# Tensor-engine order of attention spreading, projection, key and score work in the main unit loop, and two-operation scaling in the GpSimd split of the attention weights

A Trainium2 kernel in raw Bass, reviewed for correctness before it was run.

## The reference

~~~python
import numpy as np
import jax
import jax.numpy as jnp
def _softmax(x, axis=-1):
    return jax.nn.softmax(x, axis=axis)
def _gelu(x):
    return jax.nn.gelu(x, approximate=True)
def _silu(x):
    return jax.nn.silu(x)
def _sigmoid(x):
    return jax.nn.sigmoid(x)
def _layernorm(x, axis=-1, eps=1e-05):
    m = jnp.mean(x, axis=axis, keepdims=True)
    v = jnp.var(x, axis=axis, keepdims=True)
    return (x - m) / jnp.sqrt(v + eps)
def _scatter_add(tgt, idx, src, axis=0):
    return tgt.at[idx].add(src)
def _segment_sum(src, seg, n):
    return jax.ops.segment_sum(src, seg, n)
kernel_name = 'mk_rec_standalone_d1_rec_r8_1fd4c3'
def setup_inputs(seed: int=0):
    np.random.seed(seed)
    _w = jnp.asarray
    def _rec_inputs():
        import jax
        import jax.numpy as jnp
        _rk = jax.random.key(seed)
        r_candidate_features = -0.000928989 + 1.00043 * jax.random.normal(jax.random.fold_in(_rk, 1), (512, 128), jnp.float32)
        r_history_features = -7.74141e-05 + 0.99993 * jax.random.normal(jax.random.fold_in(_rk, 2), (512, 200, 128), jnp.float32)
        r_history_length = jax.random.randint(jax.random.fold_in(_rk, 3), (512,), 1, 201, jnp.int32)
        return (r_candidate_features, r_history_features, r_history_length)
    r_candidate_features, r_history_features, r_history_length = _rec_inputs()
    def _L0_rec_setup():
        import jax, jax.numpy as jnp
        import numpy as np
        B, S, F, E, A = (1024, 200, 128, 64, 64)
        H1, H2, H3 = (128, 64, 32)
        EPS = 1e-05
        def _bn(x, g, be, m, v):
            return (x - m) * jax.lax.rsqrt(v + EPS) * g + be
        key = jax.random.key(seed)
        ks = jax.random.split(key, 24)
        w = lambda k, shape: jax.random.normal(k, shape, dtype=jnp.float32) * 0.05
        inp = {'candidate_features': jax.random.normal(ks[0], (B, F), dtype=jnp.float32), 'history_features': jax.random.normal(ks[1], (B, S, F), dtype=jnp.float32), 'history_length': jax.random.randint(ks[2], (B,), 1, S + 1, dtype=jnp.int32), 'Wi': w(ks[3], (F, E)), 'bi': jnp.zeros((E,), jnp.float32), 'Wq': w(ks[4], (E, A)), 'Wk': w(ks[5], (E, A)), 'Wv': w(ks[6], (A,)), 'W1': w(ks[7], (3 * E, H1)), 'b1': jnp.zeros((H1,), jnp.float32), 'g1': jnp.ones((H1,), jnp.float32), 'be1': jnp.zeros((H1,), jnp.float32), 'm1': w(ks[8], (H1,)), 'v1': jax.random.uniform(ks[9], (H1,), jnp.float32, 0.5, 1.5), 'W2': w(ks[10], (H1, H2)), 'b2': jnp.zeros((H2,), jnp.float32), 'g2': jnp.ones((H2,), jnp.float32), 'be2': jnp.zeros((H2,), jnp.float32), 'm2': w(ks[11], (H2,)), 'v2': jax.random.uniform(ks[12], (H2,), jnp.float32, 0.5, 1.5), 'W3': w(ks[13], (H2, H3)), 'b3': jnp.zeros((H3,), jnp.float32), 'g3': jnp.ones((H3,), jnp.float32), 'be3': jnp.zeros((H3,), jnp.float32), 'm3': w(ks[14], (H3,)), 'v3': jax.random.uniform(ks[15], (H3,), jnp.float32, 0.5, 1.5), 'Wo': w(ks[16], (H3, 1)), 'bo': jnp.zeros((1,), jnp.float32)}
        return inp
    _L0_rec_all = _L0_rec_setup()
    _L0_rec_in = {k: v for k, v in _L0_rec_all.items() if k in ('Wi', 'bi', 'Wq', 'Wk', 'Wv', 'W1', 'b1', 'g1', 'be1', 'm1', 'v1', 'W2', 'b2', 'g2', 'be2', 'm2', 'v2', 'W3', 'b3', 'g3', 'be3', 'm3', 'v3', 'Wo', 'bo')}
    del _L0_rec_all
    return {'r_candidate_features': r_candidate_features, 'r_history_features': r_history_features, 'r_history_length': r_history_length, 'L0_rec_Wi': _L0_rec_in['Wi'], 'L0_rec_bi': _L0_rec_in['bi'], 'L0_rec_Wq': _L0_rec_in['Wq'], 'L0_rec_Wk': _L0_rec_in['Wk'], 'L0_rec_Wv': _L0_rec_in['Wv'], 'L0_rec_W1': _L0_rec_in['W1'], 'L0_rec_b1': _L0_rec_in['b1'], 'L0_rec_g1': _L0_rec_in['g1'], 'L0_rec_be1': _L0_rec_in['be1'], 'L0_rec_m1': _L0_rec_in['m1'], 'L0_rec_v1': _L0_rec_in['v1'], 'L0_rec_W2': _L0_rec_in['W2'], 'L0_rec_b2': _L0_rec_in['b2'], 'L0_rec_g2': _L0_rec_in['g2'], 'L0_rec_be2': _L0_rec_in['be2'], 'L0_rec_m2': _L0_rec_in['m2'], 'L0_rec_v2': _L0_rec_in['v2'], 'L0_rec_W3': _L0_rec_in['W3'], 'L0_rec_b3': _L0_rec_in['b3'], 'L0_rec_g3': _L0_rec_in['g3'], 'L0_rec_be3': _L0_rec_in['be3'], 'L0_rec_m3': _L0_rec_in['m3'], 'L0_rec_v3': _L0_rec_in['v3'], 'L0_rec_Wo': _L0_rec_in['Wo'], 'L0_rec_bo': _L0_rec_in['bo']}
def reference(r_candidate_features, r_history_features, r_history_length, L0_rec_Wi, L0_rec_bi, L0_rec_Wq, L0_rec_Wk, L0_rec_Wv, L0_rec_W1, L0_rec_b1, L0_rec_g1, L0_rec_be1, L0_rec_m1, L0_rec_v1, L0_rec_W2, L0_rec_b2, L0_rec_g2, L0_rec_be2, L0_rec_m2, L0_rec_v2, L0_rec_W3, L0_rec_b3, L0_rec_g3, L0_rec_be3, L0_rec_m3, L0_rec_v3, L0_rec_Wo, L0_rec_bo):
    import jax
    import jax.numpy as jnp
    def _L0_rec_ref(candidate_features, history_features, history_length, Wi, bi, Wq, Wk, Wv, W1, b1, g1, be1, m1, v1, W2, b2, g2, be2, m2, v2, W3, b3, g3, be3, m3, v3, Wo, bo):
        import jax, jax.numpy as jnp
        import numpy as np
        B, S, F, E, A = (1024, 200, 128, 64, 64)
        H1, H2, H3 = (128, 64, 32)
        EPS = 1e-05
        def _bn(x, g, be, m, v):
            return (x - m) * jax.lax.rsqrt(v + EPS) * g + be
        cand = candidate_features @ Wi + bi
        hist = history_features @ Wi + bi
        qh = cand @ Wq
        kh = hist @ Wk
        hidden = jax.nn.relu(qh[:, None, :] + kh)
        scores = hidden @ Wv
        seq = jnp.arange(hist.shape[1])
        mask = seq[None, :] < history_length[:, None]
        scores = jnp.where(mask, scores, -1000000000.0)
        attn = jax.nn.softmax(scores, axis=1)
        interest = jnp.einsum('bs,bse->be', attn, hist)
        lens = history_length[:, None].astype(hist.dtype)
        avg = jnp.sum(hist * mask[:, :, None], axis=1) / lens
        x = jnp.concatenate([interest, cand, avg], axis=1)
        x = jax.nn.relu(_bn(x @ W1 + b1, g1, be1, m1, v1))
        x = jax.nn.relu(_bn(x @ W2 + b2, g2, be2, m2, v2))
        x = jax.nn.relu(_bn(x @ W3 + b3, g3, be3, m3, v3))
        logits = x @ Wo + bo
        return jax.nn.sigmoid(logits)[:, 0]
    y = _L0_rec_ref(r_candidate_features, r_history_features, r_history_length, L0_rec_Wi, L0_rec_bi, L0_rec_Wq, L0_rec_Wk, L0_rec_Wv, L0_rec_W1, L0_rec_b1, L0_rec_g1, L0_rec_be1, L0_rec_m1, L0_rec_v1, L0_rec_W2, L0_rec_b2, L0_rec_g2, L0_rec_be2, L0_rec_m2, L0_rec_v2, L0_rec_W3, L0_rec_b3, L0_rec_g3, L0_rec_be3, L0_rec_m3, L0_rec_v3, L0_rec_Wo, L0_rec_bo)
    return y
_drawn_inputs = setup_inputs
def setup_inputs(seed=0):
    import zlib
    import numpy as np
    out = dict(_drawn_inputs(seed))
    spreads = {'L0_rec_bi': (0.0, 0.8),
     'L0_rec_b1': (0.0, 2.0),
     'L0_rec_g1': (1.0, 0.6),
     'L0_rec_be1': (0.0, 0.8),
     'L0_rec_b2': (0.0, 2.0),
     'L0_rec_g2': (1.0, 0.6),
     'L0_rec_be2': (0.0, 2.0),
     'L0_rec_b3': (0.0, 2.0),
     'L0_rec_g3': (1.0, 0.6),
     'L0_rec_be3': (0.0, 2.0)}
    factors = {'r_candidate_features': 8.0,
     'r_history_features': 8.0,
     'L0_rec_Wi': 8.0,
     'L0_rec_Wq': 8.0,
     'L0_rec_Wk': 8.0,
     'L0_rec_Wv': 8.0,
     'L0_rec_W1': 8.0,
     'L0_rec_m1': 37.767,
     'L0_rec_v1': 8.0,
     'L0_rec_W2': 8.0,
     'L0_rec_m2': 64.0,
     'L0_rec_v2': 8.0,
     'L0_rec_W3': 8.0,
     'L0_rec_m3': 64.0,
     'L0_rec_v3': 8.0,
     'L0_rec_Wo': 3.724}
    for name, (base, spread) in spreads.items():
        noise = np.random.default_rng([zlib.crc32(name.encode()), seed]).standard_normal(out[name].shape)
        drawn = base * np.exp(spread * noise) if base else spread * noise
        out[name] = jnp.asarray(drawn.astype(out[name].dtype))
    for name, factor in factors.items():
        out[name] = (out[name] * factor).astype(out[name].dtype)
    return out
~~~

## The kernel before

This version passed the check below.

~~~python
from contextlib import ExitStack
import concourse.bass as bass
from concourse import mybir
F32 = mybir.dt.float32
BF16 = mybir.dt.bfloat16
I32 = mybir.dt.int32
ALU = mybir.AluOpType
ACT = mybir.ActivationFunctionType
USERS, SEQ, FEAT, EMB = 512, 200, 128, 64
HID1, HID2, HID3 = 128, 64, 32
BN_EPS = 1e-05
MASKED = -1e30
HALF = USERS // 2
QUADS = HALF // 2
QCOLS = 2 * SEQ
UNITS = QUADS // 2
SB_QUADS = 8
SB_UNITS = SB_QUADS // 2
SB_PAIRS = 2 * SB_QUADS
SUPERBLOCKS = QUADS // SB_QUADS
LAST = SUPERBLOCKS - 1
LOAD_SLOTS = 6
KEPT_SLOTS = 20
HID_SLOTS = 2 * SB_QUADS
DELAY = 9
SCORE_AT = SB_UNITS + 1
MAX_AT = SCORE_AT + 1
WARMUPS = 8
COPIES = 3
TILE_ROWS = 8
MLP_PARTS = (slice(0, HALF - SB_PAIRS), slice(HALF - SB_PAIRS, HALF))
FREE_AT = LAST * SB_QUADS
PARAM_COLS = {}
_at = 0
for _name, _width in (("wi", EMB), ("wiT", FEAT), ("wk2", 2 * EMB), ("wq2", 2 * EMB), ("bi", 1), ("wv", 1),
                      ("keep1", 1), ("keep2", 1), ("w1", 3 * HID1), ("w2", HID2), ("w3", HID3), ("wo", 1),
                      ("bo", 1), ("b", 3), ("g", 3), ("be", 3), ("m", 3), ("v", 3)):
    PARAM_COLS[_name] = (_at, _width)
    _at += _width
PARAMS = _at
EARLY = PARAM_COLS["w1"][0]
def build(nc, hist_dram, cand_dram, params_dram, lens_dram, out_dram):
    with ExitStack() as ctx:
        def sb(name, shape, dt=F32):
            return ctx.enter_context(nc.sbuf_tensor(name, shape, dt))
        def psum(name, shape):
            return ctx.enter_context(nc.psum_tensor(name, shape, F32))
        def sem(name):
            return ctx.enter_context(nc.semaphore(name))
        params = sb("params", [128, PARAMS])
        def param(name, rows=slice(0, 128)):
            at, width = PARAM_COLS[name]
            return params[rows, at:at + width]
        def key_weights(h):
            at = PARAM_COLS["wk2"][0]
            return params[64 * h:64 * h + 64, at:at + EMB]
        history = sb("history", [128, LOAD_SLOTS, 2, 4, SEQ])
        candT = sb("candT", [128, 2, QUADS, 2])
        warmup = sb("warmup", [128, QCOLS], BF16)
        lens_raw = sb("lens_raw", [128, HALF + SUPERBLOCKS], I32)
        lens = sb("lens", [128, HALF + SUPERBLOCKS])
        pair_len = lens[:, 0:HALF]
        row_len = lens[:, HALF:HALF + SUPERBLOCKS]
        folded = sb("folded", [128, EMB])
        wv_rows = sb("wv_rows", [128, 4, 32])
        cand = sb("cand", [128, HALF])
        query_bias = sb("query_bias", [128, 1])
        query = sb("query", [128, HALF])
        item = sb("item", [128, SEQ])
        spread = sb("spread", [128, SB_PAIRS, 2, EMB], BF16)
        hidden = sb("hidden", [128, HID_SLOTS, 2, SEQ])
        kept = sb("kept", [128, KEPT_SLOTS, 2, SEQ])
        scratch = sb("scratch", [128, 2, 2, SEQ])
        mask_bias = sb("mask_bias", [128, 2, SEQ])
        scores = sb("scores", [128, 2, SEQ])
        neg_max = sb("neg_max", [128, 2])
        weights = sb("weights", [128, 2, SEQ])
        weight_sum = sb("weight_sum", [128, 2])
        inv_sum = sb("inv_sum", [128, 2])
        part_a = sb("part_a", [128, SEQ], BF16)
        part_b = sb("part_b", [128, SEQ], BF16)
        attn = sb("attn", [128, SEQ])
        rest = sb("rest", [128, SEQ])
        parts = sb("parts", [128, 2, SEQ], BF16)
        hist_sum = sb("hist_sum", [128, HALF])
        attended = sb("attended", [128, HALF])
        interest = sb("interest", [128, HALF])
        average = sb("average", [128, HALF])
        inv_len = sb("inv_len", [128, HALF])
        count = sb("count", [128, HALF])
        bn_scale = sb("bn_scale", [128, 3])
        bn_shift = sb("bn_shift", [128, 3])
        bn_power = sb("bn_power", [128, 3])
        x1 = sb("x1", [HID1, 2, HALF])
        x2 = sb("x2", [HID2, 2, HALF])
        x3 = sb("x3", [HID3, 2, HALF])
        table_loader = sb("table_loader", [1, 1])
        result = sb("result", [1, 2, HALF])
        hist_ps = psum("hist_ps", [128, 2, 512])
        key_ps = psum("key_ps", [128, 2, 512])
        score_ps = psum("score_ps", [128, 2, 512])
        attn_ps = psum("attn_ps", [128, 2, 512])
        w1 = param("w1").rearrange("p (c n) -> p c n", c=3)
        z1 = key_ps[:, :, 0:HALF]
        z2, z3, z4 = (score_ps[0:n, bank, :].rearrange("p (h n) -> p h n", h=2)
                      for n, bank in ((HID2, 0), (HID3, 0), (1, 1)))
        def attn_bank(q):
            if q >= FREE_AT:
                return (attn_ps[:, 0, :], attn_ps[:, 1, :], hist_ps[:, 0, :], hist_ps[:, 1, :])[q % 4]
            return attn_ps[:, q % 2, :]
        warmup_cleared = sem("warmup_cleared")
        early_landed = sem("early_landed")
        late_landed = sem("late_landed")
        cand_landed = sem("cand_landed")
        lens_landed = sem("lens_landed")
        batch_landed = [sem(f"batch_landed{i}") for i in range(LOAD_SLOTS)]
        first_quad_landed = sem("first_quad_landed")
        item_made = sem("item_made")
        spread_made = sem("spread_made")
        wv_steps = sem("wv_steps")
        wv_ready = sem("wv_ready")
        lens_ready = sem("lens_ready")
        folded_product = sem("folded_product")
        folded_ready = sem("folded_ready")
        bias_product = sem("bias_product")
        bias_ready = sem("bias_ready")
        query_product = sem("query_product")
        query_ready = sem("query_ready")
        cand_product = sem("cand_product")
        cand_ready = sem("cand_ready")
        hist_ready = sem("hist_ready")
        masked_summed = sem("masked_summed")
        key_ready = sem("key_ready")
        relu_done = sem("relu_done")
        scored = sem("scored")
        mask_ready = sem("mask_ready")
        max_ready = sem("max_ready")
        exp_done = sem("exp_done")
        inv_ready = sem("inv_ready")
        split_steps = sem("split_steps")
        parts_ready = sem("parts_ready")
        attn_spread = sem("attn_spread")
        attn_summed = sem("attn_summed")
        bn_steps = sem("bn_steps")
        bn_ready = sem("bn_ready")
        count_ready = sem("count_ready")
        inv_len_ready = sem("inv_len_ready")
        mean_steps = sem("mean_steps")
        average_ready = sem("average_ready")
        interest_ready = sem("interest_ready")
        z1_ready = sem("z1_ready")
        x1_ready = sem("x1_ready")
        z2_ready = sem("z2_ready")
        x2_ready = sem("x2_ready")
        z3_ready = sem("z3_ready")
        x3_ready = sem("x3_ready")
        z4_ready = sem("z4_ready")
        result_ready = sem("result_ready")
        result_stored = sem("result_stored")
        block = ctx.enter_context(nc.Block())
        def wait(eng, semaphore, value):
            if value > 0:
                eng.wait_ge(semaphore, value)
        @block.sync
        def _(sp):
            def load(unit):
                wait(sp, hist_ready, 2 * (unit - LOAD_SLOTS + 1))
                slot = unit % LOAD_SLOTS
                sp.dma_start(history[:, slot, :, :, :].rearrange("f h p s -> f (h p s)"),
                             hist_dram[unit, :, :]).then_inc(batch_landed[slot], 16)
            hist_quads = hist_dram[0, :, :].rearrange("f (h p s) -> f h p s", h=2, p=4)
            sp.dma_start(params[:, 0:EARLY], params_dram[:, 0:EARLY]).then_inc(early_landed, 16)
            sp.dma_start(history[:, 0, :, 0:2, :], hist_quads[:, :, 0:2, :]).then_inc(first_quad_landed, 16)
            sp.dma_start(lens_raw[:, :], lens_dram).then_inc(lens_landed, 16)
            sp.dma_start(history[:, 0, :, 2:4, :], hist_quads[:, :, 2:4, :]).then_inc(batch_landed[0], 16)
            sp.dma_start(candT[:, :, :, :].rearrange("f u g h -> f (u g h)"), cand_dram).then_inc(cand_landed, 16)
            for unit in range(1, UNITS):
                load(unit)
                if unit == LOAD_SLOTS - 1:
                    sp.dma_start(params[:, EARLY:PARAMS], params_dram[:, EARLY:PARAMS]).then_inc(late_landed, 16)
            sp.wait_ge(result_ready, 2)
            sp.dma_start(out_dram.rearrange("(a n) -> a n", a=1), result[:, :, :].rearrange("a h n -> a (h n)")).then_inc(result_stored, 16)
            sp.wait_ge(result_stored, 16)
        @block.gpsimd
        def _(pool):
            pool.iota(item[:, :], pattern=[[1, SEQ]], base=0, channel_multiplier=0,
                      allow_small_or_imprecise_dtypes=True).then_inc(item_made, 1)
            pool.memset(wv_rows[:, :, :], 0.0).then_inc(wv_steps, 1)
            pool.wait_ge(wv_steps, 1)
            wv_view = wv_rows[:, :, :].rearrange("p k (c n) -> p k c n", n=TILE_ROWS)
            for u in range(2):
                v = wv_view[64 * u:64 * u + 64, :, 0:COPIES, :]
                pool.affine_select(out=v, in_=v, compare_op=ALU.not_equal, fill=1.0, base=u,
                                   pattern=[[2, 4], [0, COPIES], [-1, TILE_ROWS]],
                                   channel_multiplier=0).then_inc(wv_steps, 1)
            pool.wait_ge(wv_steps, 3)
            pool.wait_ge(early_landed, 16)
            pool.tensor_scalar(wv_rows[:, :, :], wv_rows[:, :, :], param("wv"), None, ALU.mult).then_inc(wv_ready, 1)
            by_tile = spread[:, :, :, :].rearrange("p (c m) h e -> p c m h e", m=4)
            pool.memset(spread[:, :, :, :], 0.0).then_inc(spread_made, 1)
            for copy in range(COPIES):
                for h in range(2):
                    v = by_tile[:, :, :, h, :]
                    if h == 0:
                        pool.wait_ge(spread_made, 2 * copy + 1)
                    pool.affine_select(out=v, in_=v, compare_op=ALU.not_equal, fill=1.0,
                                       base=-TILE_ROWS * copy - 4 * h, pattern=[[-32, 4], [-1, 4], [0, EMB]],
                                       channel_multiplier=1).then_inc(spread_made, 1)
            def mask(j):
                wait(pool, max_ready, j - 1)
                pool.tensor_scalar(mask_bias[:, j % 2, :], item[:, :], row_len[:, j:j + 1], MASKED,
                                   ALU.is_ge, ALU.mult).then_inc(mask_ready, 1)
            def split(j):
                bank = j % 2
                done = 4 * j
                pool.wait_ge(inv_ready, j + 1)
                wait(pool, parts_ready, j)
                pool.tensor_scalar(attn[:, :], weights[:, bank, :], inv_sum[:, bank:bank + 1], None,
                                   ALU.mult).then_inc(split_steps, 1)
                pool.tensor_scalar(part_a[:, :], weights[:, bank, :], inv_sum[:, bank:bank + 1], param("keep1"),
                                   ALU.mult, ALU.mult).then_inc(split_steps, 1)
                pool.wait_ge(split_steps, done + 2)
                pool.tensor_tensor(rest[:, :], attn[:, :], part_a[:, :], ALU.subtract).then_inc(split_steps, 1)
                pool.wait_ge(split_steps, done + 3)
                pool.tensor_scalar(part_b[:, :], rest[:, :], param("keep2"), None, ALU.mult).then_inc(split_steps, 1)
                pool.wait_ge(split_steps, done + 4)
                wait(pool, attn_spread, SB_QUADS * (j - 1))
                pool.tensor_tensor(parts[:, bank, :], rest[:, :], part_b[:, :], ALU.subtract).then_inc(parts_ready, 1)
            pool.wait_ge(lens_ready, 1)
            mask(0)
            mask(1)
            pool.tensor_scalar(count[:, :], pair_len, float(SEQ), 0.0, ALU.min, ALU.max).then_inc(count_ready, 1)
            pool.wait_ge(late_landed, 16)
            pool.memset(bn_power[:, :], -0.5).then_inc(bn_steps, 1)
            pool.tensor_scalar(bn_scale[:, :], param("v"), BN_EPS, None, ALU.add).then_inc(bn_steps, 1)
            pool.tensor_tensor(bn_shift[:, :], param("b"), param("m"), ALU.subtract).then_inc(bn_steps, 1)
            pool.wait_ge(bn_steps, 3)
            pool.tensor_tensor(bn_scale[:, :], bn_scale[:, :], bn_power[:, :], ALU.pow).then_inc(bn_steps, 1)
            pool.wait_ge(bn_steps, 4)
            pool.tensor_tensor(bn_scale[:, :], bn_scale[:, :], param("g"), ALU.mult).then_inc(bn_steps, 1)
            pool.wait_ge(bn_steps, 5)
            pool.tensor_tensor(bn_shift[:, :], bn_shift[:, :], bn_scale[:, :], ALU.mult).then_inc(bn_steps, 1)
            pool.wait_ge(bn_steps, 6)
            pool.tensor_tensor(bn_shift[:, :], bn_shift[:, :], param("be"), ALU.add).then_inc(bn_ready, 1)
            for j in range(LAST):
                split(j)
                if j + 2 <= LAST:
                    mask(j + 2)
        @block.scalar
        def _(act):
            def relu(unit, quads=(0, 1)):
                act.wait_ge(key_ready, unit + 1)
                wait(act, scored, unit // SB_UNITS - 1)
                for at in quads:
                    g = 2 * unit + at
                    for h in range(2):
                        act.activation(hidden[:, g % HID_SLOTS, h, :], key_ps[:, h, at * SEQ:(at + 1) * SEQ], ACT.Relu,
                                       bias=query[:, 2 * g + h:2 * g + h + 1]).then_inc(relu_done, 1)
            def exponent(j):
                bank = j % 2
                act.wait_ge(max_ready, j + 1)
                wait(act, parts_ready, j - 1)
                act.activation(weights[:, bank, :], scores[:, bank, :], ACT.Exp, bias=neg_max[:, bank:bank + 1], scale=-1.0,
                               accum_out=weight_sum[:, bank:bank + 1]).then_inc(exp_done, 1)
            def mlp_stage(n, stage):
                pairs = MLP_PARTS[n]
                if stage == 1:
                    act.wait_ge(bn_ready, 1)
                    act.wait_ge(z1_ready, n + 1)
                    act.activation(x1[:, :, pairs], z1[:, :, pairs], ACT.Relu, bias=bn_shift[:, 0:1],
                                   scale=bn_scale[:, 0:1]).then_inc(x1_ready, 1)
                if stage == 2:
                    act.wait_ge(z2_ready, n + 1)
                    act.activation(x2[:, :, pairs], z2[:, :, pairs], ACT.Relu, bias=bn_shift[0:HID2, 1:2],
                                   scale=bn_scale[0:HID2, 1:2]).then_inc(x2_ready, 1)
                if stage == 3:
                    act.wait_ge(z3_ready, n + 1)
                    act.activation(x3[:, :, pairs], z3[:, :, pairs], ACT.Relu, bias=bn_shift[0:HID3, 2:3],
                                   scale=bn_scale[0:HID3, 2:3]).then_inc(x3_ready, 1)
                if stage == 4:
                    act.wait_ge(z4_ready, n + 1)
                    act.activation(result[:, :, pairs], z4[:, :, pairs], ACT.Sigmoid,
                                   bias=param("bo", slice(0, 1))).then_inc(result_ready, 1)
            act.wait_ge(bias_product, 1)
            act.activation(query_bias[:, :], attn_ps[:, 1, 0:1], ACT.Copy).then_inc(bias_ready, 1)
            act.wait_ge(query_product, 1)
            act.wait_ge(bias_ready, 1)
            act.activation(query[:, :], attn_ps[:, 0, 0:HALF], ACT.Identity, bias=query_bias[:, 0:1]).then_inc(query_ready, 1)
            act.wait_ge(cand_product, 1)
            act.activation(cand[:, :], score_ps[:, 0, 0:HALF], ACT.Identity, bias=param("bi")).then_inc(cand_ready, 1)
            act.wait_ge(query_ready, 1)
            for unit in range(UNITS):
                j, at = divmod(unit + 1 - MAX_AT, SB_UNITS)
                relu(unit, (0,))
                if at == 0 and j >= 0:
                    exponent(j)
                relu(unit, (1,))
            exponent(LAST)
            act.activation(table_loader[:, :], param("bo", slice(0, 1)), ACT.Sigmoid)
            for stage in range(1, 4):
                mlp_stage(0, stage)
            mlp_stage(1, 1)
            mlp_stage(1, 2)
            mlp_stage(0, 4)
            mlp_stage(1, 3)
            mlp_stage(1, 4)
        @block.tensor
        def _(pe):
            def keep_busy():
                pe.matmul(score_ps[:, 1, 0:QCOLS], warmup[:, 0:128], warmup[:, :], start=True, stop=True)
            def queries():
                for name in ("wk2", "wq2"):
                    product = pe.matmul(attn_ps[:, 1, 0:1], param(name, slice(0, EMB)), param("bi", slice(0, EMB)),
                                        start=(name == "wk2"), stop=(name == "wq2"))
                product.then_inc(bias_product, 1)
                pe.wait_ge(cand_landed, 16)
                pe.wait_ge(folded_ready, 1)
                for u in range(2):
                    product = pe.matmul(attn_ps[64 * u:64 * u + 64, 0, 0:HALF], folded[:, :],
                                        candT[:, u, :, :].rearrange("f g h -> f (g h)"), start=True, stop=True)
                product.then_inc(query_product, 1)
                for h in range(2):
                    product = pe.matmul(score_ps[64 * h:64 * h + 64, 0, 0:HALF], param("wi"),
                                        candT[:, :, :, h].rearrange("f u g -> f g u"), start=True, stop=True)
                product.then_inc(cand_product, 1)
            def project(g):
                unit, at = divmod(g, 2)
                slot = unit % LOAD_SLOTS
                if g == 0:
                    pe.wait_ge(first_quad_landed, 16)
                elif at == 0 or g == 1:
                    pe.wait_ge(batch_landed[slot], 16 * (unit // LOAD_SLOTS + 1))
                wait(pe, masked_summed, 2 * (g - 1))
                for h in range(2):
                    product = pe.matmul(hist_ps[64 * h:64 * h + 64, g % 2, 0:QCOLS], param("wi"),
                                        history[:, slot, h, 2 * at:2 * at + 2, :].rearrange("f p s -> f (p s)"),
                                        start=True, stop=True)
                product.then_inc(hist_ready, 1)
            def keys(unit):
                first = 2 * unit % KEPT_SLOTS
                pe.wait_ge(masked_summed, 4 * (unit + 1))
                wait(pe, relu_done, 4 * unit)
                for u in range(2):
                    for h in range(2):
                        product = pe.matmul(key_ps[64 * u:64 * u + 64, h, 0:QCOLS], key_weights(h),
                                            kept[64 * h:64 * h + 64, first:first + 2, u, :], start=True, stop=True)
                product.then_inc(key_ready, 1)
            def score(j):
                pe.wait_ge(relu_done, 2 * SB_QUADS * (j + 1))
                wait(pe, max_ready, j - 1)
                for k in range(4):
                    for c in range(4):
                        quad = (SB_QUADS * j + 2 * c + k % 2) % HID_SLOTS
                        product = pe.matmul(score_ps[32 * c:32 * c + 32, j % 2, 0:SEQ], wv_rows[:, k, :],
                                            hidden[:, quad, k // 2, :], start=(k == 0), stop=(k == 3))
                product.then_inc(scored, 1)
            def spread_attn(q):
                j, quad = divmod(q, SB_QUADS)
                if quad == 0:
                    pe.wait_ge(parts_ready, j + 1)
                if FREE_AT + 2 <= q < FREE_AT + 4:
                    pe.wait_ge(masked_summed, HALF)
                else:
                    wait(pe, attn_summed, 2 * (q - (4 if q >= FREE_AT + 4 else 2)) + 2)
                bank = attn_bank(q)
                for u in range(2):
                    for h in range(2):
                        product = pe.matmul(bank[64 * h:64 * h + 64, u * SEQ:(u + 1) * SEQ], spread[:, 2 * quad + u, h, :],
                                            parts[:, j % 2, :], start=True, stop=True)
                product.then_inc(attn_spread, 1)
            def mlp_stage(n, stage):
                pairs = MLP_PARTS[n]
                if stage == 0:
                    pe.wait_ge(late_landed, 16)
                    pe.wait_ge(average_ready, n + 1)
                    for c, x in ((1, cand), (2, average)):
                        for h in range(2):
                            rows = slice(64 * h, 64 * h + 64)
                            pe.matmul(z1[:, h, pairs], w1[rows, c, :], x[rows, pairs],
                                      start=(c == 1), stop=False, skip_group_check=True)
                if stage == 1:
                    pe.wait_ge(interest_ready, n + 1)
                    for h in range(2):
                        rows = slice(64 * h, 64 * h + 64)
                        product = pe.matmul(z1[:, h, pairs], w1[rows, 0, :], interest[rows, pairs],
                                            start=False, stop=True, skip_group_check=True)
                    product.then_inc(z1_ready, 1)
                if stage == 2:
                    pe.wait_ge(x1_ready, n + 1)
                    pe.matmul(z2[:, :, pairs], param("w2"), x1[:, :, pairs], start=True, stop=True).then_inc(z2_ready, 1)
                if stage == 3:
                    pe.wait_ge(x2_ready, n + 1)
                    pe.matmul(z3[:, :, pairs], param("w3", slice(0, HID2)), x2[:, :, pairs],
                              start=True, stop=True).then_inc(z3_ready, 1)
                if stage == 4:
                    pe.wait_ge(max_ready, SUPERBLOCKS)
                    pe.wait_ge(x3_ready, n + 1)
                    pe.matmul(z4[:, :, pairs], param("wo", slice(0, HID3)), x3[:, :, pairs],
                              start=True, stop=True).then_inc(z4_ready, 1)
            pe.wait_ge(warmup_cleared, 1)
            for _ in range(WARMUPS):
                keep_busy()
            pe.wait_ge(early_landed, 16)
            pe.matmul(attn_ps[:, 0, 0:EMB], param("wiT", slice(0, EMB)), param("wq2", slice(0, EMB))[:, 0:EMB],
                      start=True, stop=True).then_inc(folded_product, 1)
            for unit in range(UNITS):
                if unit >= DELAY:
                    if unit == DELAY:
                        pe.wait_ge(spread_made, 1 + 2 * COPIES)
                        pe.wait_ge(query_ready, 1)
                    spread_attn(2 * (unit - DELAY))
                    spread_attn(2 * (unit - DELAY) + 1)
                project(2 * unit)
                project(2 * unit + 1)
                if unit == 0:
                    queries()
                if unit >= 1:
                    keys(unit - 1)
                j, at = divmod(unit - SCORE_AT, SB_UNITS)
                if at == 0 and j >= 0:
                    if j == 0:
                        pe.wait_ge(wv_ready, 1)
                        pe.wait_ge(cand_ready, 1)
                    score(j)
            q = 2 * (UNITS - DELAY)
            spread_attn(q)
            spread_attn(q + 1)
            keys(UNITS - 1)
            spread_attn(q + 2)
            spread_attn(q + 3)
            score(LAST)
            for q in range(q + 4, FREE_AT):
                spread_attn(q)
            mlp_stage(0, 0)
            for q in range(FREE_AT, FREE_AT + 2):
                spread_attn(q)
            mlp_stage(0, 1)
            spread_attn(FREE_AT + 2)
            mlp_stage(0, 2)
            spread_attn(FREE_AT + 3)
            spread_attn(FREE_AT + 4)
            mlp_stage(0, 3)
            for q in range(FREE_AT + 5, QUADS):
                spread_attn(q)
            mlp_stage(1, 0)
            mlp_stage(1, 1)
            mlp_stage(1, 2)
            mlp_stage(0, 4)
            mlp_stage(1, 3)
            mlp_stage(1, 4)
        @block.vector
        def _(dve):
            def masked_sum(g):
                dve.wait_ge(hist_ready, g + 1)
                for u in range(2):
                    col = 2 * g + u
                    dve.scalar_tensor_tensor(out=kept[:, g % KEPT_SLOTS, u, :], in0=item[:, :], scalar=pair_len[:, col:col + 1],
                                             in1=hist_ps[:, g % 2, u * SEQ:(u + 1) * SEQ], op0=ALU.is_lt, op1=ALU.mult,
                                             accum_out=hist_sum[:, col:col + 1]).then_inc(masked_summed, 1)
            def attended_sum(q, users=(0, 1)):
                dve.wait_ge(attn_spread, q + 1)
                wait(dve, attn_summed, 2 * (q - 1))
                bank = attn_bank(q)
                for u in users:
                    col = 2 * q + u
                    dve.tensor_tensor_reduce(scratch[:, q % 2, u, :], bank[:, u * SEQ:(u + 1) * SEQ],
                                             kept[:, q % KEPT_SLOTS, u, :], 1.0, 0.0, ALU.mult, ALU.add,
                                             attended[:, col:col + 1]).then_inc(attn_summed, 1)
            def maximum(j):
                bank = j % 2
                dve.wait_ge(scored, j + 1)
                dve.wait_ge(mask_ready, j + 1)
                wait(dve, exp_done, j - 1)
                dve.tensor_tensor_reduce(scores[:, bank, :], score_ps[:, bank, 0:SEQ], mask_bias[:, bank, :], -1.0, 3e38,
                                         ALU.add, ALU.min, neg_max[:, bank:bank + 1]).then_inc(max_ready, 1)
            def invert(j):
                bank = j % 2
                dve.wait_ge(exp_done, j + 1)
                dve.reciprocal(inv_sum[:, bank:bank + 1], weight_sum[:, bank:bank + 1]).then_inc(inv_ready, 1)
            def mean(n):
                pairs = MLP_PARTS[n]
                dve.scalar_tensor_tensor(out=average[:, pairs], in0=count[:, pairs], scalar=param("bi"),
                                         in1=hist_sum[:, pairs], op0=ALU.mult, op1=ALU.add).then_inc(mean_steps, 1)
                dve.wait_ge(mean_steps, 1 + n)
                dve.tensor_tensor(average[:, pairs], average[:, pairs], inv_len[:, pairs],
                                  ALU.mult).then_inc(average_ready, 1)
            def store_interest(n):
                pairs = MLP_PARTS[n]
                dve.wait_ge(attn_summed, pairs.stop)
                dve.tensor_scalar(interest[:, pairs], attended[:, pairs], param("bi"), None,
                                  ALU.add).then_inc(interest_ready, 1)
            dve.memset(warmup[:, :], 0.0).then_inc(warmup_cleared, 1)
            dve.wait_ge(folded_product, 1)
            dve.tensor_copy(folded[:, :], attn_ps[:, 0, 0:EMB]).then_inc(folded_ready, 1)
            dve.wait_ge(lens_landed, 16)
            dve.tensor_copy(lens[:, :], lens_raw[:, :]).then_inc(lens_ready, 1)
            dve.wait_ge(lens_ready, 1)
            dve.wait_ge(item_made, 1)
            for unit in range(UNITS):
                masked_sum(2 * unit)
                j, at = divmod(unit - MAX_AT - 1, SB_UNITS)
                if at == 0 and j >= 0:
                    invert(j)
                masked_sum(2 * unit + 1)
                j, at = divmod(unit - MAX_AT, SB_UNITS)
                if at == 0 and j >= 0:
                    maximum(j)
                if unit >= DELAY:
                    attended_sum(2 * (unit - DELAY))
                    attended_sum(2 * (unit - DELAY) + 1)
            q = 2 * (UNITS - DELAY)
            dve.wait_ge(early_landed, 16)
            dve.wait_ge(count_ready, 1)
            dve.wait_ge(masked_summed, HALF)
            attended_sum(q)
            attended_sum(q + 1)
            attended_sum(q + 2)
            dve.reciprocal(inv_len[:, :], pair_len).then_inc(inv_len_ready, 1)
            attended_sum(q + 3)
            maximum(LAST)
            attended_sum(q + 4)
            attended_sum(q + 5)
            invert(LAST)
            attended_sum(q + 6)
            bank = LAST % 2
            inverse = inv_sum[:, bank:bank + 1]
            done = 4 * LAST
            dve.wait_ge(parts_ready, LAST)
            dve.wait_ge(inv_ready, LAST + 1)
            dve.tensor_scalar(attn[:, :], weights[:, bank, :], inverse, None, ALU.mult).then_inc(split_steps, 1)
            dve.tensor_scalar(part_a[:, :], weights[:, bank, :], inverse, param("keep1"),
                              ALU.mult, ALU.mult).then_inc(split_steps, 1)
            attended_sum(q + 7, (0,))
            dve.wait_ge(split_steps, done + 2)
            dve.tensor_tensor(rest[:, :], attn[:, :], part_a[:, :], ALU.subtract).then_inc(split_steps, 1)
            attended_sum(q + 7, (1,))
            dve.wait_ge(split_steps, done + 3)
            dve.tensor_scalar(part_b[:, :], rest[:, :], param("keep2"), None, ALU.mult).then_inc(split_steps, 1)
            dve.wait_ge(inv_len_ready, 1)
            mean(0)
            dve.wait_ge(split_steps, done + 4)
            dve.wait_ge(attn_spread, SB_QUADS * (LAST - 1))
            dve.tensor_tensor(parts[:, bank, :], rest[:, :], part_b[:, :], ALU.subtract).then_inc(parts_ready, 1)
            for q in range(q + 8, FREE_AT):
                attended_sum(q)
            store_interest(0)
            mean(1)
            for q in range(FREE_AT, QUADS):
                attended_sum(q)
            store_interest(1)
def kernel(**inputs):
    import numpy as np
    import concourse.bacc as bacc
    from concourse.bass_utils import run_bass_kernel_spmd
    take = {name: np.ascontiguousarray(value) for name, value in inputs.items()}
    hist = take["r_history_features"].reshape(2, UNITS, 4, SEQ, FEAT).transpose(1, 4, 0, 2, 3)
    hist = np.ascontiguousarray(hist).reshape(UNITS, FEAT, 2 * 4 * SEQ)
    cand = take["r_candidate_features"].reshape(2, QUADS, 2, FEAT).transpose(3, 2, 1, 0)
    cand = np.ascontiguousarray(cand).reshape(FEAT, USERS)
    length = take["r_history_length"]
    lens = np.zeros((128, HALF + SUPERBLOCKS), length.dtype)
    lens[0:64, 0:HALF] = length[0:HALF]
    lens[64:128, 0:HALF] = length[HALF:USERS]
    rows = length.reshape(2, SUPERBLOCKS, 4, 4).transpose(2, 0, 3, 1).reshape(4, TILE_ROWS, SUPERBLOCKS)
    row_view = lens[:, HALF:].reshape(4, 32, SUPERBLOCKS)
    for copy in range(COPIES):
        row_view[:, TILE_ROWS * copy:TILE_ROWS * (copy + 1)] = rows
    lens[:, HALF:] = row_view.reshape(128, SUPERBLOCKS)
    params = np.zeros((128, PARAMS), np.float32)
    def put(name, value, column=0, halves=1):
        at = PARAM_COLS[name][0] + column
        value = value.reshape(value.shape[0], -1)
        n, width = value.shape
        for h in range(halves):
            params[64 * h:64 * h + n, at:at + width] = value
    put("wi", take["L0_rec_Wi"])
    put("wiT", take["L0_rec_Wi"].T)
    for name, source in (("wk2", "Wk"), ("wq2", "Wq")):
        for copy in range(2):
            put(name, take[f"L0_rec_{source}"], copy * EMB, halves=2)
    for name, source in (("bi", "bi"), ("wv", "Wv")):
        put(name, take[f"L0_rec_{source}"], halves=2)
    row_copy = np.arange(128) % 32 // TILE_ROWS
    put("keep1", (row_copy >= 1).astype(np.float32))
    put("keep2", (row_copy >= 2).astype(np.float32))
    for c in range(3):
        put("w1", take["L0_rec_W1"][EMB * c:EMB * (c + 1)], c * HID1, halves=2)
    put("w2", take["L0_rec_W2"])
    put("w3", take["L0_rec_W3"])
    put("wo", take["L0_rec_Wo"])
    put("bo", take["L0_rec_bo"])
    for layer in range(3):
        for name in ("b", "g", "be", "m", "v"):
            put(name, take[f"L0_rec_{name}{layer + 1}"], layer)
    nc = bacc.Bacc("TRN2", target_bir_lowering=False, num_devices=1)
    arrays = {"history_dram": hist, "candidates_dram": cand, "parameters_dram": params, "lengths_dram": lens}
    aps = [nc.dram_tensor(name, a.shape, mybir.dt.from_np(a.dtype), kind="ExternalInput").ap()
           for name, a in arrays.items()]
    out = nc.dram_tensor("probability", (USERS,), F32, kind="ExternalOutput").ap()
    build(nc, *aps, out)
    return run_bass_kernel_spmd(nc, [arrays], core_ids=[0]).results[0]["probability"]
~~~

## The change

In each steady-state unit the tensor engine now projects the new history, computes keys and scores first, and spreads the delayed attention weights afterwards. The projections the vector engine needs next therefore do not queue behind the same unit's spreading matmuls. The two single-operation `tensor_scalar` calls in the GpSimd `split` take the two-operation form with a neutral multiply by 1.0. The arithmetic is meant to stay the same.

~~~diff
--- before.py
+++ after.py
@@ -214,16 +214,17 @@
                 bank = j % 2
                 done = 4 * j
                 pool.wait_ge(inv_ready, j + 1)
                 wait(pool, parts_ready, j)
-                pool.tensor_scalar(attn[:, :], weights[:, bank, :], inv_sum[:, bank:bank + 1], None,
-                                   ALU.mult).then_inc(split_steps, 1)
+                pool.tensor_scalar(attn[:, :], weights[:, bank, :], inv_sum[:, bank:bank + 1], 1.0,
+                                   ALU.mult, ALU.mult).then_inc(split_steps, 1)
                 pool.tensor_scalar(part_a[:, :], weights[:, bank, :], inv_sum[:, bank:bank + 1], param("keep1"),
                                    ALU.mult, ALU.mult).then_inc(split_steps, 1)
                 pool.wait_ge(split_steps, done + 2)
                 pool.tensor_tensor(rest[:, :], attn[:, :], part_a[:, :], ALU.subtract).then_inc(split_steps, 1)
                 pool.wait_ge(split_steps, done + 3)
-                pool.tensor_scalar(part_b[:, :], rest[:, :], param("keep2"), None, ALU.mult).then_inc(split_steps, 1)
+                pool.tensor_scalar(part_b[:, :], rest[:, :], param("keep2"), 1.0,
+                                   ALU.mult, ALU.mult).then_inc(split_steps, 1)
                 pool.wait_ge(split_steps, done + 4)
                 wait(pool, attn_spread, SB_QUADS * (j - 1))
                 pool.tensor_tensor(parts[:, bank, :], rest[:, :], part_b[:, :], ALU.subtract).then_inc(parts_ready, 1)
             pool.wait_ge(lens_ready, 1)
@@ -403,14 +404,8 @@
             pe.wait_ge(early_landed, 16)
             pe.matmul(attn_ps[:, 0, 0:EMB], param("wiT", slice(0, EMB)), param("wq2", slice(0, EMB))[:, 0:EMB],
                       start=True, stop=True).then_inc(folded_product, 1)
             for unit in range(UNITS):
-                if unit >= DELAY:
-                    if unit == DELAY:
-                        pe.wait_ge(spread_made, 1 + 2 * COPIES)
-                        pe.wait_ge(query_ready, 1)
-                    spread_attn(2 * (unit - DELAY))
-                    spread_attn(2 * (unit - DELAY) + 1)
                 project(2 * unit)
                 project(2 * unit + 1)
                 if unit == 0:
                     queries()
@@ -421,8 +416,14 @@
                     if j == 0:
                         pe.wait_ge(wv_ready, 1)
                         pe.wait_ge(cand_ready, 1)
                     score(j)
+                if unit >= DELAY:
+                    if unit == DELAY:
+                        pe.wait_ge(spread_made, 1 + 2 * COPIES)
+                        pe.wait_ge(query_ready, 1)
+                    spread_attn(2 * (unit - DELAY))
+                    spread_attn(2 * (unit - DELAY) + 1)
             q = 2 * (UNITS - DELAY)
             spread_attn(q)
             spread_attn(q + 1)
             keys(UNITS - 1)
~~~

## The check

The check is the build for the chip, then a run in the instruction-level simulator with its race detector on. The run must end, and the outputs must be finite and agree with the reference within bounds. The ways it can end:

A. it passes
B. a data race: two accesses to the same memory (SBUF, PSUM or DRAM) that nothing orders, a PSUM bank conflict among them
C. a semaphore race: a wait that different increments can meet, or an increment or clear that is not ordered with a wait and can change what the wait sees
D. deadlock or hang: instructions wait on each other for ever, whether the build finds the cycle, the simulator stops, or the run times out
E. NaN or inf turns up in an output or on the way
F. wrong values: finite, but they differ from the reference by more than the check allows
G. a read of memory that was never written or still holds another tile's data, or an access out of bounds
H. the build refuses the kernel: no space, an operand or instruction that the hardware rules do not allow, or a check of the builder such as low-precision accumulation
I. the chip stops the program with an error

## The review, before the run

**Scalar change.** `inv_sum` or `param("keep2")` followed by the immediate 1.0 with `ALU.mult, ALU.mult` gives the same values. `mask` already pairs a [P,1] scalar with an immediate on this engine. `split_steps` still counts four per superblock.

**Deadlock.**
- For u >= 9 the tensor engine runs project(2u), project(2u+1), keys(u-1), perhaps score, then spread_attn(2u-18) and spread_attn(2u-17).
- The spreads wait for `attn_summed` through quads 2u-20 and 2u-19. The vector engine issues those sums in its unit u-1, fed by spreads in tensor unit u-1.
- project(2u+1) needs `masked_summed` 4u, which comes from vector unit u-1 before its attended sums.
- spread_attn(8j) at u = 4j+9 needs `parts_ready` j+1. That follows invert(j) in vector unit 4j+7 and exponent(j) in scalar unit 4j+5.
- score(j) at u = 4j+5 needs relu units through 4j+3.
- Every wait points backwards, and the tail is unchanged. No cycle was found.

**PSUM.**
- `hist_ps`: project waits `masked_summed, 2 * (g - 1)`.
- `attn_ps`: spread_attn still waits for the sum two quads back. The first spreads still follow `query_ready`.
- `key_ps` waits `relu_done`, and `score_ps` waits `max_ready`. All are safe.

**Other buffers.**
- `parts` is guarded by `attn_spread`, and `hidden` by `scored`.
- `history` is guarded by `hist_ready`.
- `weights` and `scores` use their old chains.
- No semaphore gained a second producer.

**`kept`, the least trusted place.** `masked_sum(g)` writes `kept[:, g % KEPT_SLOTS, u, :]` with 20 slots, so it overwrites quad g-20. That slot has two readers, keys and attended_sum.

keys((g-20)//2) precedes project(g) on the tensor engine, and `dve.wait_ge(hist_ready, g + 1)` covers it.

The attended_sum reader was previously covered through the tensor engine:
- project(2u) followed spread_attn(2u-17).
- That spread waited `attn_summed` >= 2*(2u-19)+2 = 4u-36, so quads 2u-20 and 2u-19 were complete.
- Those are exactly the quads that masked_sum(2u) and masked_sum(2u+1) overwrite. The margin was zero.

Now project(2u) follows only spread_attn(2u-19), whose wait is 4u-40, so completion is known only through quad 2u-21.

Concretely at u = 10:
- The last spread before project(20) is spread_attn(1). Its wait value is 0, so `wait()` emits nothing.
- project(20) waits `masked_summed` 38, which precedes attended_sum(0).
- attended_sum(0) and attended_sum(1) have no positive `attn_summed` wait.
- masked_sum(20) therefore writes slot 0, which attended_sum(0) read, with no completion semaphore between them.

The same gap recurs for every later unit. attended_sum(2u-19) itself waits only for 4u-40, and the waits in invert and maximum prove nothing newer.

Both accesses are on the vector engine in program order, with three instructions between each read and its overwrite. The Trainium skill's VectorE page measures same-engine read-after-write as unsafe without a semaphore, but shows no stale result for write-after-read. Values in simulation should therefore stay right.

What remains is whether the race detector takes same-engine issue order as enough. The surrounding code suggests it may not:
- attended_sum double-buffers a throw-away `scratch` and waits `wait(dve, attn_summed, 2 * (q - 1))` against a same-engine rewrite.
- `wait(pool, parts_ready, j)` in `split` stands between the reads of `rest` and `part_b` and their next writes on the same engine, though the `split_steps` waits cover those pairs too.
- Unsynchronised repeats appear only in tensor-engine PSUM writes such as `keep_busy`.

Twenty-two slots would restore the missing edge: masked_sum(2u) and masked_sum(2u+1) would then overwrite quads 2u-22 and 2u-21, which 4u-40 covers.

**Numerics and shapes.** Matmul operands and accumulation groups are unchanged, and no new uninitialised read appears.

Chances: A 39%, B 54%, C 1%, D 2%, E 0.5%, F 1.5%, G 0.5%, H 1%, I 0.5%.

Forecast: B

## The result

The version failed with a data race.

~~~text
RaceCondition: Single-core race (core 0)
WRITE(kept) without proper synchronization with prior op READ(kept) which is DVE instruction #47, but this WRITE is only synchronized with DVE instructions through #44.
Prior Instruction I-2897 : DVE TENSOR_TENSOR_REDUCE wait:S[attn_spread]>=1 out=[dt.float32@scratch_set:[[800, 128], [1, 200]], dt.float32@attended_set:[[256, 128], [1, 1]]] in=[dt.float32@attn_ps_set:[[1024, 128], [1, 200]], dt.float32@kept_set:[[8000, 128], [1, 200]], 0, 1] isa_opcode=174 verify=True op_name=TENSOR_TENSOR_REDUCE rd1_en=True subdim=0 shape=CustomDveShape.TTSS imm2=0.0 row=2 perf_max=0 stateful=False 
Current Instruction I-2903 : DVE TensorScalarPtr wait:S[hist_ready]>=21 out=[dt.float32@kept_set:[[8000, 128], [1, 200]], dt.float32@hist_sum_set+40:[[256, 128], [1, 1]]] in=[dt.float32@item_set:[[200, 128], [1, 200]], dt.float32@lens_set+40:[[272, 128], [1, 1]], dt.float32@hist_ps_set:[[1024, 128], [1, 200]]] op0=AluOpType.is_lt reverse0=False op1=AluOpType.mult reverse1=False apply_transpose=False is_tensor_scalar_addr=False is_scalar_tensor_tensor=True is_tensor_tensor_scan=False negate_second_output=False  update:S[masked_summed]++1
~~~

## The repair

A later version passed the same check. Against the failing version:

~~~diff
--- before.py
+++ after.py
@@ -453,6 +453,7 @@
         def _(dve):
             def masked_sum(g):
                 dve.wait_ge(hist_ready, g + 1)
+                wait(dve, attn_summed, 2 * (g - KEPT_SLOTS + 1))
                 for u in range(2):
                     col = 2 * g + u
                     dve.scalar_tensor_tensor(out=kept[:, g % KEPT_SLOTS, u, :], in0=item[:, :], scalar=pair_len[:, col:col + 1],
~~~

## Why

**Fault.** The moved block in the tensor engine's unit loop caused the race. `spread_attn(2 * (unit - DELAY))` and `spread_attn(2 * (unit - DELAY) + 1)` used to come before `project(2 * unit)`. They now come after `score(j)`.

`kept` has `KEPT_SLOTS = 20` slots, so `masked_sum(g)` overwrites the slot of quad g-20. One reader of that slot is `attended_sum(g-20)`, on the same vector engine. Before the change `masked_sum` had no direct wait for that reader. Its only wait was `dve.wait_ge(hist_ready, g + 1)`, so the ordering reached it through the tensor engine.

**Old order.** In unit u, spread_attn(2u-17) preceded project(2u). It waits `attn_summed` >= 2*(2u-19)+2 = 4u-36, which means the sums through quad 2u-19 are complete. The `hist_ready` increment of project(2u) carried that fact back to the vector engine. masked_sum(2u) and masked_sum(2u+1) overwrite quads 2u-20 and 2u-19, so the cover was exact, with nothing spare.

**New order.** The last spread before project(2u) is spread_attn(2u-19), in the previous unit. It waits only for 4u-40, which covers quads through 2u-21. Both overwritten quads fall outside it.

**First trip, unit 10.**
- spread_attn(0) and spread_attn(1) ran in unit 9. Their wait values are -2 and 0, so `wait` emits nothing.
- project(20) waits `masked_summed` >= 38, which covers masked_sum(0) through masked_sum(18).
- The vector engine in unit 9 issues masked_sum(18), masked_sum(19), attended_sum(0) and attended_sum(1). `invert` and `maximum` do not fall in that unit.
- In unit 10 it issues masked_sum(20), which writes slot 0.

**Match with the message.** The write waits `S[hist_ready]>=21` and its accumulator goes to `hist_sum_set+40`. That is masked_sum(20), user 0. The read waits `S[attn_spread]>=1` and writes `attended_set` at offset 0. That is attended_sum(0), user 0.

Counting back from the read at #47 over data instructions, the two of masked_sum(19) are #46 and #45, and the second of masked_sum(18) is #44. "Synchronized with DVE instructions through #44" is therefore the 38 that project(20) waited for.

**Repair.** `wait(dve, attn_summed, 2 * (g - KEPT_SLOTS + 1))` in `masked_sum` makes the dependency direct. For g = 20 the value is 2, both increments of attended_sum(0). For g = 21 it is 4, which adds attended_sum(1). For g <= 19 nothing is emitted.

It cannot block. attended_sum(g-20) stands earlier in the same vector stream, in unit g//2 - 1. It is a true completion wait on the reader, so it cures the missing order and does not merely silence the check.

The other reader, `keys`, needs nothing new. It still precedes project(g) on the tensor engine, and `hist_ready` covers it.

**Unrelated lines.** The repaired version keeps the moved spreads and the 1.0 operands in `split`, and it passes. The `split` edit has nothing to do with the race.

**Not settled.** Whether the unrepaired version's values would have agreed is not shown, because the run reports the race instead. Twenty-two slots would also restore the indirect cover by the same arithmetic (not run). The speed cost of the added wait is not shown either.

## On a chip

Nothing shown establishes harm on a chip: both accesses are on the vector engine in program order, the read is issued first, and three vector instructions stand between it and the overwrite. The Trainium skill's page on VectorE perf modes measures stale data for an unsynchronised same-engine read after write, but gives no measurement for a write after a read between two instructions. The checker's objection is certain; damage looks unlikely but is not ruled out.

## The review in hindsight

The forecast was B, and the place named as least trusted was the one reported. The deciding step was to write both guarantees in the same variable: "That spread waited `attn_summed` >= 2*(2u-19)+2 = 4u-36" against "whose wait is 4u-40". It then worked out unit 10, where `wait()` emits nothing and project(20) waits `masked_summed` 38. The tool's #44 is that same 38.

It left one question open, whether the detector accepts same-engine issue order, and put B at only 54%. One of its clues was sound: `attended_sum` waits for its own earlier sums before rewriting `scratch`, which would be pointless if program order were enough. That clue is a write after write; the run confirms the same strictness for a write after a read.

One small inexactness: "three instructions between each read and its overwrite" is a minimum. In unit 11 `invert(1)` stands before masked_sum(23), which makes four for that quad. This does not affect the conclusion.

## What to carry to other kernels

When work is reordered on one engine, list the buffers whose reuse on other engines was ordered only through that engine's waits, and recompute what each later increment still proves. Write the old and new guarantees as a slot or quad index and compare them with the ring depth; a ring with zero margin loses its cover when the wait that gave it moves one trip later. This race detector does not accept program order on the vector engine as ordering a write after a read, so a ring slot's writer on that engine needs a wait, direct or carried by another engine, for every reader of the slot on another engine, and a wait or an explicit drain for every reader on its own engine.
